# PSUM rearranged into one MLP bank and a ring of seven score banks, with the last row tile cut into four column chunks

A Trainium2 kernel in raw Bass, reviewed for correctness before it was run.

## The reference

~~~python
import numpy as np
import jax
import jax.numpy as jnp
def _softmax(x, axis=-1):
    return jax.nn.softmax(x, axis=axis)
def _gelu(x):
    return jax.nn.gelu(x, approximate=True)
def _silu(x):
    return jax.nn.silu(x)
def _sigmoid(x):
    return jax.nn.sigmoid(x)
def _layernorm(x, axis=-1, eps=1e-05):
    m = jnp.mean(x, axis=axis, keepdims=True)
    v = jnp.var(x, axis=axis, keepdims=True)
    return (x - m) / jnp.sqrt(v + eps)
def _scatter_add(tgt, idx, src, axis=0):
    return tgt.at[idx].add(src)
def _segment_sum(src, seg, n):
    return jax.ops.segment_sum(src, seg, n)
kernel_name = 'mk_rec_standalone_d1_rec_r8_57d027'
def setup_inputs(seed: int=0):
    np.random.seed(seed)
    _w = jnp.asarray
    def _rec_inputs():
        import jax
        import jax.numpy as jnp
        _rk = jax.random.key(seed)
        r_interactions = jnp.stack([jax.random.randint(jax.random.fold_in(jax.random.fold_in(_rk, 1), 0), (512,), 1, 9997, jnp.int32), jax.random.randint(jax.random.fold_in(jax.random.fold_in(_rk, 1), 1), (512,), 7, 1250, jnp.int32)], axis=1)
        return r_interactions
    r_interactions = _rec_inputs()
    def _L0_rec_setup():
        import jax, jax.numpy as jnp
        import numpy as np
        NUM_USERS = 12500
        NUM_ITEMS = 1250
        USER_DIM = 32
        ITEM_DIM = 32
        H1 = 128
        H2 = 128
        BATCH = 512
        key = jax.random.key(seed)
        ks = jax.random.split(key, 10)
        interactions = jax.random.randint(ks[0], (BATCH, 2), 0, NUM_ITEMS, dtype=jnp.int64)
        users_emb_w = jax.random.normal(ks[1], (NUM_USERS, USER_DIM), dtype=jnp.float32)
        items_emb_w = jax.random.normal(ks[2], (NUM_ITEMS, ITEM_DIM), dtype=jnp.float32)
        d_in = USER_DIM + ITEM_DIM
        w1 = jax.random.normal(ks[3], (H1, d_in), dtype=jnp.float32) / np.sqrt(d_in)
        b1 = jnp.zeros((H1,), dtype=jnp.float32)
        w2 = jax.random.normal(ks[4], (H2, H1), dtype=jnp.float32) / np.sqrt(H1)
        b2 = jnp.zeros((H2,), dtype=jnp.float32)
        head_in = NUM_ITEMS + H2
        w_head = jax.random.normal(ks[5], (NUM_ITEMS, head_in), dtype=jnp.float32) / np.sqrt(head_in)
        b_head = jnp.zeros((NUM_ITEMS,), dtype=jnp.float32)
        return {'interactions': interactions, 'users_emb_w': users_emb_w, 'items_emb_w': items_emb_w, 'w1': w1, 'b1': b1, 'w2': w2, 'b2': b2, 'w_head': w_head, 'b_head': b_head}
    _L0_rec_all = _L0_rec_setup()
    _L0_rec_in = {k: v for k, v in _L0_rec_all.items() if k in ('users_emb_w', 'items_emb_w', 'w1', 'b1', 'w2', 'b2', 'w_head', 'b_head')}
    del _L0_rec_all
    return {'r_interactions': r_interactions, 'L0_rec_users_emb_w': _L0_rec_in['users_emb_w'], 'L0_rec_items_emb_w': _L0_rec_in['items_emb_w'], 'L0_rec_w1': _L0_rec_in['w1'], 'L0_rec_b1': _L0_rec_in['b1'], 'L0_rec_w2': _L0_rec_in['w2'], 'L0_rec_b2': _L0_rec_in['b2'], 'L0_rec_w_head': _L0_rec_in['w_head'], 'L0_rec_b_head': _L0_rec_in['b_head']}
def reference(r_interactions, L0_rec_users_emb_w, L0_rec_items_emb_w, L0_rec_w1, L0_rec_b1, L0_rec_w2, L0_rec_b2, L0_rec_w_head, L0_rec_b_head):
    import jax
    import jax.numpy as jnp
    def _L0_rec_ref(interactions, users_emb_w, items_emb_w, w1, b1, w2, b2, w_head, b_head):
        import jax, jax.numpy as jnp
        import numpy as np
        NUM_USERS = 12500
        NUM_ITEMS = 1250
        USER_DIM = 32
        ITEM_DIM = 32
        H1 = 128
        H2 = 128
        BATCH = 512
        users = interactions[:, 0]
        items = interactions[:, 1]
        all_embed = jnp.concatenate([users_emb_w[users], items_emb_w[items]], axis=1)
        h = jax.nn.relu(all_embed @ w1.T + b1)
        h = jax.nn.relu(h @ w2.T + b2)
        cross = jax.nn.one_hot(items, NUM_ITEMS, dtype=h.dtype)
        head_in = jnp.concatenate([cross, h], axis=1)
        return jax.nn.sigmoid(head_in @ w_head.T + b_head)
    y = _L0_rec_ref(r_interactions, L0_rec_users_emb_w, L0_rec_items_emb_w, L0_rec_w1, L0_rec_b1, L0_rec_w2, L0_rec_b2, L0_rec_w_head, L0_rec_b_head)
    return y
_drawn_inputs = setup_inputs
def setup_inputs(seed=0):
    import zlib
    import numpy as np
    out = dict(_drawn_inputs(seed))
    spreads = {'L0_rec_b1': (0.0, 0.8), 'L0_rec_b2': (0.0, 0.762), 'L0_rec_b_head': (0.0, 0.1)}
    factors = {}
    for name, (base, spread) in spreads.items():
        noise = np.random.default_rng([zlib.crc32(name.encode()), seed]).standard_normal(out[name].shape)
        drawn = base * np.exp(spread * noise) if base else spread * noise
        out[name] = jnp.asarray(drawn.astype(out[name].dtype))
    for name, factor in factors.items():
        out[name] = (out[name] * factor).astype(out[name].dtype)
    return out
~~~

## The kernel before

This version passed the check below.

~~~python
from contextlib import ExitStack
import concourse.bass as bass
from concourse import mybir
ALU = mybir.AluOpType
ACT = mybir.ActivationFunctionType
F32 = mybir.dt.float32
BF16 = mybir.dt.bfloat16
I32 = mybir.dt.int32
P = 128
BANK = 512
WITH_ROW = 1
WARM_UPS = 12
DMA = 16
BIAS_PARTS = 3
def rec_scores_kernel(nc: bass.Bass, interactions: bass.AP, users_emb: bass.AP, items_emb: bass.AP, item_rows: bass.AP,
                      mlp_weights: bass.AP, head_h: bass.AP, b_head: bass.AP, out: bass.AP):
    B = interactions.shape[0]
    T = B // P
    DU = users_emb.shape[1]
    N = head_h.shape[1]
    DI = items_emb.shape[1]
    D = DU + DI
    H = head_h.shape[0]
    BP = b_head.shape[0]
    BC = b_head.shape[1]
    NB = -(-N // BANK)
    cols = [(c * BANK, min(N, (c + 1) * BANK)) for c in range(NB)]
    assert B % P == 0 and H == P and BP * BC == N
    with ExitStack() as ctx:
        def sb(name, shape, dt=F32):
            return ctx.enter_context(nc.sbuf_tensor(name, shape, dt))
        def psum(name, shape):
            return ctx.enter_context(nc.psum_tensor(name, shape, F32))
        def sem(name):
            return ctx.enter_context(nc.semaphore(name))
        index = sb("index", [P, T, 2], I32)
        rows = sb("rows", [P, T, D + N])
        scores = rows[:, :, D:D + N]
        early_emb = sb("early_emb", [P, T, D])
        probs = sb("probs", [P, T, N])
        mlp_w = sb("mlp_w", [P, 2 * H + 2])
        w1T = mlp_w[0:D, 0:H]
        w2T = mlp_w[:, H:2 * H]
        b1 = mlp_w[:, 2 * H:2 * H + 1]
        b2 = mlp_w[:, 2 * H + 1:2 * H + 2]
        head_w = sb("head_w", [H, N])
        bias_raw = sb("bias_raw", [BP, BC])
        bias_rest = sb("bias_rest", [BP, 2, BC])
        bias_part = sb("bias_part", [BP, BIAS_PARTS, BC], BF16)
        bias_rows = sb("bias_rows", [BIAS_PARTS, N], BF16)
        ones = sb("ones", [BIAS_PARTS, P], BF16)
        ident = sb("ident", [P, P])
        warm = sb("warm", [P, 1])
        embT = sb("embT", [D, 2, P])
        h1 = sb("h1", [H, 2, P])
        h2 = sb("h2", [H, 2, P])
        mlp_ps = psum("mlp_ps", [P, 2, BANK])
        score_ps = psum("score_ps", [P, 2 * NB, BANK])
        emb = [rows[:, t, 0:D] if t == WITH_ROW else early_emb[:, t, :] for t in range(T)]
        index_in = sem("index_in")
        weights_in = sem("weights_in")
        head_in = sem("head_in")
        bias_in = sem("bias_in")
        bias_rows_in = [sem(f"bias_rows_in{k}") for k in range(BIAS_PARTS)]
        users_in = [sem(f"users_in{t}") for t in range(T)]
        items_in = [sem(f"items_in{t}") for t in range(T)]
        rows_in = [sem(f"rows_in{t}") for t in range(T)]
        items_in[WITH_ROW] = rows_in[WITH_ROW]
        ident_step = sem("ident_step")
        ones_set = sem("ones_set")
        bias_step = sem("bias_step")
        turned = sem("turned")
        embT_set = sem("embT_set")
        layer1 = sem("layer1")
        h1_set = sem("h1_set")
        layer2 = sem("layer2")
        h2_set = sem("h2_set")
        scored = sem("scored")
        added = sem("added")
        probs_set = sem("probs_set")
        stored = sem("stored")
        out_rows = out.rearrange("(p t) n -> p t n", t=T)
        block = ctx.enter_context(nc.Block())
        @block.sync
        def _(sp):
            sp.dma_start(index[:, :, :], interactions.rearrange("(p t) k -> p t k", t=T)).then_inc(index_in, DMA)
            sp.dma_start(mlp_w[:, :], mlp_weights).then_inc(weights_in, DMA)
            for k in range(BIAS_PARTS):
                sp.wait_ge(bias_step, 1 + 2 * k)
                sp.dma_start(bias_rows[k:k + 1, :], bias_part[:, k, :]).then_inc(bias_rows_in[k], DMA)
            for t in range(T):
                for c, (a, b) in enumerate(cols):
                    sp.wait_ge(probs_set, NB * t + c + 1)
                    sp.dma_start(out_rows[:, t, a:b], probs[:, t, a:b]).then_inc(stored, DMA)
            sp.wait_ge(stored, DMA * T * NB)
        @block.gpsimd
        def _(pool):
            pool.memset(ident[:, :], 0.0).then_inc(ident_step, 1)
            pool.wait_ge(ident_step, 1)
            pool.affine_select(out=ident[:, :], in_=ident[:, :], compare_op=ALU.not_equal, fill=1.0,
                               base=0, pattern=[[-1, P]], channel_multiplier=1).then_inc(ident_step, 1)
            pool.wait_ge(index_in, DMA)
            def gather(out, table, t, which, landed):
                pool.indirect_dma_start(
                    out=out, out_offset=None, in_=table,
                    in_offset=bass.IndirectOffsetOnAxis(ap=index[:, t, which:which + 1], axis=0)).then_inc(landed, DMA)
            def users(t):
                gather(emb[t][:, 0:DU], users_emb, t, 0, users_in[t])
            def items(t):
                gather(emb[t][:, DU:D], items_emb, t, 1, items_in[t])
            def whole_rows(t):
                gather(rows[:, t, DU:D + N], item_rows, t, 1, rows_in[t])
            users(0)
            items(0)
            whole_rows(1)
            users(1)
            whole_rows(0)
            for t in range(2, T):
                users(t)
                items(t)
                whole_rows(t)
        @block.tensor
        def _(pe):
            def turn(t):
                pe.wait_ge(users_in[t], DMA)
                pe.wait_ge(items_in[t], DMA)
                pe.transpose(mlp_ps[0:D, t % 2, 0:P], emb[t], ident[:, :]).then_inc(turned, 1)
            def first(t):
                pe.wait_ge(embT_set, t + 1)
                pe.matmul(mlp_ps[:, t % 2, 0:P], w1T, embT[:, t % 2, :], start=True, stop=True).then_inc(layer1, 1)
            def second(t):
                pe.wait_ge(h1_set, t + 1)
                pe.matmul(mlp_ps[:, t % 2, 0:P], w2T, h1[:, t % 2, :], start=True, stop=True).then_inc(layer2, 1)
            def bias(t, c):
                a, b = cols[c]
                if t >= 2:
                    pe.wait_ge(added, NB * (t - 2) + c + 1)
                pe.matmul(score_ps[:, NB * (t % 2) + c, 0:b - a], ones[:, :], bias_rows[:, a:b],
                          start=True, stop=False)
            def score(t, c):
                a, b = cols[c]
                if c == 0:
                    pe.wait_ge(h2_set, t + 1)
                pe.matmul(score_ps[:, NB * (t % 2) + c, 0:b - a], h2[:, t % 2, :], head_w[:, a:b],
                          start=False, stop=True).then_inc(scored, 1)
            def keep_warm(n):
                for _ in range(n):
                    pe.matmul(score_ps[:, 2 * NB - 1, 0:P], ident[:, :], ident[:, :], start=True, stop=True)
            pe.wait_ge(ident_step, 2)
            keep_warm(WARM_UPS)
            pe.wait_ge(weights_in, DMA)
            turn(0)
            keep_warm(1)
            pe.wait_ge(ones_set, 1)
            for k in range(BIAS_PARTS):
                pe.wait_ge(bias_rows_in[k], DMA)
            bias(0, 0)
            bias(0, 1)
            first(0)
            keep_warm(2)
            bias(0, 2)
            bias(1, 0)
            second(0)
            keep_warm(2)
            bias(1, 1)
            bias(1, 2)
            turn(1)
            pe.wait_ge(head_in, DMA)
            for t in range(T):
                if t >= 2:
                    bias(t, 0)
                score(t, 0)
                if t + 1 < T:
                    first(t + 1)
                if t >= 2:
                    bias(t, 1)
                score(t, 1)
                if t + 1 < T:
                    second(t + 1)
                if t >= 2:
                    bias(t, 2)
                score(t, 2)
                if t + 2 < T:
                    turn(t + 2)
        @block.vector
        def _(dve):
            dve.memset(ones[:, :], 1.0).then_inc(ones_set, 1)
            dve.wait_ge(bias_in, DMA)
            rest = bias_raw[:, :]
            for k in range(BIAS_PARTS):
                dve.tensor_copy(bias_part[:, k, :], rest).then_inc(bias_step, 1)
                if k < BIAS_PARTS - 1:
                    dve.wait_ge(bias_step, 2 * k + 1)
                    dve.tensor_tensor(bias_rest[:, k, :], rest, bias_part[:, k, :], ALU.subtract).then_inc(bias_step, 1)
                    dve.wait_ge(bias_step, 2 * k + 2)
                    rest = bias_rest[:, k, :]
            def relu1(t):
                dve.wait_ge(layer1, t + 1)
                dve.tensor_scalar(h1[:, t % 2, :], mlp_ps[:, t % 2, 0:P], b1, 0.0, ALU.add, ALU.max).then_inc(h1_set, 1)
            def add(t, c):
                a, b = cols[c]
                dve.wait_ge(scored, NB * t + c + 1)
                dve.tensor_tensor(scores[:, t, a:b], score_ps[:, NB * (t % 2) + c, 0:b - a],
                                  scores[:, t, a:b], ALU.add).then_inc(added, 1)
            dve.wait_ge(weights_in, DMA)
            relu1(0)
            for t in range(T):
                if t + 1 < T:
                    relu1(t + 1)
                dve.wait_ge(rows_in[t], DMA)
                for c in range(NB):
                    add(t, c)
        @block.scalar
        def _(act):
            act.dma_start(bias_raw[:, :], b_head).then_inc(bias_in, DMA)
            act.dma_start(head_w[:, :], head_h).then_inc(head_in, DMA)
            act.wait_ge(ident_step, 2)
            act.activation(warm[:, :], ident[:, 0:1], ACT.Sigmoid)
            def copy_embT(t):
                act.wait_ge(turned, t + 1)
                act.activation(embT[:, t % 2, :], mlp_ps[0:D, t % 2, 0:P], ACT.Copy).then_inc(embT_set, 1)
            def relu2(t):
                act.wait_ge(layer2, t + 1)
                act.activation(h2[:, t % 2, :], mlp_ps[:, t % 2, 0:P], ACT.Relu, bias=b2).then_inc(h2_set, 1)
            def sigmoid(t, c):
                a, b = cols[c]
                act.wait_ge(added, NB * t + c + 1)
                act.activation(probs[:, t, a:b], scores[:, t, a:b], ACT.Sigmoid).then_inc(probs_set, 1)
            act.wait_ge(weights_in, DMA)
            copy_embT(0)
            relu2(0)
            copy_embT(1)
            for t in range(T):
                if t + 1 < T:
                    relu2(t + 1)
                if t + 2 < T:
                    copy_embT(t + 2)
                for c in range(NB):
                    sigmoid(t, c)
def kernel(r_interactions, L0_rec_users_emb_w, L0_rec_items_emb_w, L0_rec_w1, L0_rec_b1, L0_rec_w2, L0_rec_b2,
           L0_rec_w_head, L0_rec_b_head):
    import numpy as np
    import concourse.bacc as bacc
    from concourse.bass_utils import run_bass_kernel_spmd
    n_items = L0_rec_items_emb_w.shape[0]
    hidden, d_in = L0_rec_w1.shape
    headT = np.ascontiguousarray(np.transpose(L0_rec_w_head))
    item_rows = np.concatenate([L0_rec_items_emb_w, headT[0:n_items]], axis=1)
    mlp_weights = np.zeros((hidden, 2 * hidden + 2), dtype=L0_rec_w1.dtype)
    mlp_weights[0:d_in, 0:hidden] = np.transpose(L0_rec_w1)
    mlp_weights[:, hidden:2 * hidden] = np.transpose(L0_rec_w2)
    mlp_weights[:, 2 * hidden] = L0_rec_b1
    mlp_weights[:, 2 * hidden + 1] = L0_rec_b2
    spread = max(p for p in range(1, 129) if n_items % p == 0)
    arrays = {
        "interactions": np.ascontiguousarray(r_interactions),
        "users_emb": np.ascontiguousarray(L0_rec_users_emb_w),
        "items_emb": np.ascontiguousarray(L0_rec_items_emb_w),
        "item_rows": np.ascontiguousarray(item_rows),
        "mlp_weights": mlp_weights,
        "head_h": np.ascontiguousarray(headT[n_items:]),
        "b_head": np.ascontiguousarray(np.reshape(L0_rec_b_head, (spread, n_items // spread))),
    }
    nc = bacc.Bacc("TRN2", target_bir_lowering=False, num_devices=1)
    args = [nc.dram_tensor(name, a.shape, mybir.dt.from_np(a.dtype), kind="ExternalInput").ap()
            for name, a in arrays.items()]
    out = nc.dram_tensor("item_probs", (r_interactions.shape[0], n_items), F32, kind="ExternalOutput").ap()
    rec_scores_kernel(nc, *args, out)
    ran = run_bass_kernel_spmd(nc, [arrays], core_ids=[0])
    return ran.results[0]["item_probs"]
~~~

## The change

The MLP of each row tile is a serial chain of transpose, first layer and second layer, so one PSUM bank can serve it if each writer waits for the previous reader. The freed bank goes to the scores, which become a ring of seven banks indexed by a running chunk number. The bias matmul of tile 2's first chunk can then be issued before the main loop. The last tile is cut at 512, 900 and 1100, so that the closing add, sigmoid and store handle smaller pieces and the tail of the kernel is shorter.

~~~diff
--- before.py
+++ after.py
@@ -8,8 +8,9 @@
 I32 = mybir.dt.int32
 P = 128
 BANK = 512
 WITH_ROW = 1
+SCORE_BANKS = 7
 WARM_UPS = 12
 DMA = 16
 BIAS_PARTS = 3
 def rec_scores_kernel(nc: bass.Bass, interactions: bass.AP, users_emb: bass.AP, items_emb: bass.AP, item_rows: bass.AP,
@@ -22,10 +23,13 @@
     D = DU + DI
     H = head_h.shape[0]
     BP = b_head.shape[0]
     BC = b_head.shape[1]
-    NB = -(-N // BANK)
-    cols = [(c * BANK, min(N, (c + 1) * BANK)) for c in range(NB)]
+    whole = [(a, min(N, a + BANK)) for a in range(0, N, BANK)]
+    cuts = [0, 512, 900, 1100, N]
+    cols = [whole] * (T - 1) + [list(zip(cuts[:-1], cuts[1:]))]
+    start = [len(whole) * t for t in range(T)]
+    chunks = start[-1] + len(cols[-1])
     assert B % P == 0 and H == P and BP * BC == N
     with ExitStack() as ctx:
         def sb(name, shape, dt=F32):
             return ctx.enter_context(nc.sbuf_tensor(name, shape, dt))
@@ -53,10 +57,10 @@
         warm = sb("warm", [P, 1])
         embT = sb("embT", [D, 2, P])
         h1 = sb("h1", [H, 2, P])
         h2 = sb("h2", [H, 2, P])
-        mlp_ps = psum("mlp_ps", [P, 2, BANK])
-        score_ps = psum("score_ps", [P, 2 * NB, BANK])
+        mlp_ps = psum("mlp_ps", [P, BANK])
+        score_ps = psum("score_ps", [P, SCORE_BANKS, BANK])
         emb = [rows[:, t, 0:D] if t == WITH_ROW else early_emb[:, t, :] for t in range(T)]
         index_in = sem("index_in")
         weights_in = sem("weights_in")
         head_in = sem("head_in")
@@ -88,12 +92,12 @@
             for k in range(BIAS_PARTS):
                 sp.wait_ge(bias_step, 1 + 2 * k)
                 sp.dma_start(bias_rows[k:k + 1, :], bias_part[:, k, :]).then_inc(bias_rows_in[k], DMA)
             for t in range(T):
-                for c, (a, b) in enumerate(cols):
-                    sp.wait_ge(probs_set, NB * t + c + 1)
+                for c, (a, b) in enumerate(cols[t]):
+                    sp.wait_ge(probs_set, start[t] + c + 1)
                     sp.dma_start(out_rows[:, t, a:b], probs[:, t, a:b]).then_inc(stored, DMA)
-            sp.wait_ge(stored, DMA * T * NB)
+            sp.wait_ge(stored, DMA * chunks)
         @block.gpsimd
         def _(pool):
             pool.memset(ident[:, :], 0.0).then_inc(ident_step, 1)
             pool.wait_ge(ident_step, 1)
@@ -123,30 +127,33 @@
         def _(pe):
             def turn(t):
                 pe.wait_ge(users_in[t], DMA)
                 pe.wait_ge(items_in[t], DMA)
-                pe.transpose(mlp_ps[0:D, t % 2, 0:P], emb[t], ident[:, :]).then_inc(turned, 1)
+                if t >= 1:
+                    pe.wait_ge(h2_set, t)
+                pe.transpose(mlp_ps[0:D, 0:P], emb[t], ident[:, :]).then_inc(turned, 1)
             def first(t):
                 pe.wait_ge(embT_set, t + 1)
-                pe.matmul(mlp_ps[:, t % 2, 0:P], w1T, embT[:, t % 2, :], start=True, stop=True).then_inc(layer1, 1)
+                pe.matmul(mlp_ps[:, 0:P], w1T, embT[:, t % 2, :], start=True, stop=True).then_inc(layer1, 1)
             def second(t):
                 pe.wait_ge(h1_set, t + 1)
-                pe.matmul(mlp_ps[:, t % 2, 0:P], w2T, h1[:, t % 2, :], start=True, stop=True).then_inc(layer2, 1)
+                pe.matmul(mlp_ps[:, 0:P], w2T, h1[:, t % 2, :], start=True, stop=True).then_inc(layer2, 1)
             def bias(t, c):
-                a, b = cols[c]
-                if t >= 2:
-                    pe.wait_ge(added, NB * (t - 2) + c + 1)
-                pe.matmul(score_ps[:, NB * (t % 2) + c, 0:b - a], ones[:, :], bias_rows[:, a:b],
+                a, b = cols[t][c]
+                n = start[t] + c
+                if n >= SCORE_BANKS:
+                    pe.wait_ge(added, n - SCORE_BANKS + 1)
+                pe.matmul(score_ps[:, n % SCORE_BANKS, 0:b - a], ones[:, :], bias_rows[:, a:b],
                           start=True, stop=False)
             def score(t, c):
-                a, b = cols[c]
+                a, b = cols[t][c]
                 if c == 0:
                     pe.wait_ge(h2_set, t + 1)
-                pe.matmul(score_ps[:, NB * (t % 2) + c, 0:b - a], h2[:, t % 2, :], head_w[:, a:b],
+                pe.matmul(score_ps[:, (start[t] + c) % SCORE_BANKS, 0:b - a], h2[:, t % 2, :], head_w[:, a:b],
                           start=False, stop=True).then_inc(scored, 1)
             def keep_warm(n):
                 for _ in range(n):
-                    pe.matmul(score_ps[:, 2 * NB - 1, 0:P], ident[:, :], ident[:, :], start=True, stop=True)
+                    pe.matmul(score_ps[:, SCORE_BANKS - 1, 0:P], ident[:, :], ident[:, :], start=True, stop=True)
             pe.wait_ge(ident_step, 2)
             keep_warm(WARM_UPS)
             pe.wait_ge(weights_in, DMA)
             turn(0)
@@ -163,24 +170,20 @@
             second(0)
             keep_warm(2)
             bias(1, 1)
             bias(1, 2)
+            bias(2, 0)
             turn(1)
             pe.wait_ge(head_in, DMA)
             for t in range(T):
-                if t >= 2:
-                    bias(t, 0)
-                score(t, 0)
-                if t + 1 < T:
-                    first(t + 1)
-                if t >= 2:
-                    bias(t, 1)
-                score(t, 1)
-                if t + 1 < T:
-                    second(t + 1)
-                if t >= 2:
-                    bias(t, 2)
-                score(t, 2)
+                for c in range(len(cols[t])):
+                    if start[t] + c >= SCORE_BANKS:
+                        bias(t, c)
+                    score(t, c)
+                    if c == 0 and t + 1 < T:
+                        first(t + 1)
+                    if c == 1 and t + 1 < T:
+                        second(t + 1)
                 if t + 2 < T:
                     turn(t + 2)
         @block.vector
         def _(dve):
@@ -195,21 +198,21 @@
                     dve.wait_ge(bias_step, 2 * k + 2)
                     rest = bias_rest[:, k, :]
             def relu1(t):
                 dve.wait_ge(layer1, t + 1)
-                dve.tensor_scalar(h1[:, t % 2, :], mlp_ps[:, t % 2, 0:P], b1, 0.0, ALU.add, ALU.max).then_inc(h1_set, 1)
+                dve.tensor_scalar(h1[:, t % 2, :], mlp_ps[:, 0:P], b1, 0.0, ALU.add, ALU.max).then_inc(h1_set, 1)
             def add(t, c):
-                a, b = cols[c]
-                dve.wait_ge(scored, NB * t + c + 1)
-                dve.tensor_tensor(scores[:, t, a:b], score_ps[:, NB * (t % 2) + c, 0:b - a],
+                a, b = cols[t][c]
+                dve.wait_ge(scored, start[t] + c + 1)
+                dve.tensor_tensor(scores[:, t, a:b], score_ps[:, (start[t] + c) % SCORE_BANKS, 0:b - a],
                                   scores[:, t, a:b], ALU.add).then_inc(added, 1)
             dve.wait_ge(weights_in, DMA)
             relu1(0)
             for t in range(T):
                 if t + 1 < T:
                     relu1(t + 1)
                 dve.wait_ge(rows_in[t], DMA)
-                for c in range(NB):
+                for c in range(len(cols[t])):
                     add(t, c)
         @block.scalar
         def _(act):
             act.dma_start(bias_raw[:, :], b_head).then_inc(bias_in, DMA)
@@ -217,15 +220,15 @@
             act.wait_ge(ident_step, 2)
             act.activation(warm[:, :], ident[:, 0:1], ACT.Sigmoid)
             def copy_embT(t):
                 act.wait_ge(turned, t + 1)
-                act.activation(embT[:, t % 2, :], mlp_ps[0:D, t % 2, 0:P], ACT.Copy).then_inc(embT_set, 1)
+                act.activation(embT[:, t % 2, :], mlp_ps[0:D, 0:P], ACT.Copy).then_inc(embT_set, 1)
             def relu2(t):
                 act.wait_ge(layer2, t + 1)
-                act.activation(h2[:, t % 2, :], mlp_ps[:, t % 2, 0:P], ACT.Relu, bias=b2).then_inc(h2_set, 1)
+                act.activation(h2[:, t % 2, :], mlp_ps[:, 0:P], ACT.Relu, bias=b2).then_inc(h2_set, 1)
             def sigmoid(t, c):
-                a, b = cols[c]
-                act.wait_ge(added, NB * t + c + 1)
+                a, b = cols[t][c]
+                act.wait_ge(added, start[t] + c + 1)
                 act.activation(probs[:, t, a:b], scores[:, t, a:b], ACT.Sigmoid).then_inc(probs_set, 1)
             act.wait_ge(weights_in, DMA)
             copy_embT(0)
             relu2(0)
@@ -234,9 +237,9 @@
                 if t + 1 < T:
                     relu2(t + 1)
                 if t + 2 < T:
                     copy_embT(t + 2)
-                for c in range(NB):
+                for c in range(len(cols[t])):
                     sigmoid(t, c)
 def kernel(r_interactions, L0_rec_users_emb_w, L0_rec_items_emb_w, L0_rec_w1, L0_rec_b1, L0_rec_w2, L0_rec_b2,
            L0_rec_w_head, L0_rec_b_head):
     import numpy as np
~~~

## The check

The check is the build for the chip, then a run in the instruction-level simulator with its race detector on. The run must end, and the outputs must be finite and agree with the reference within bounds. The ways it can end:

A. it passes
B. a data race: two accesses to the same memory (SBUF, PSUM or DRAM) that nothing orders, a PSUM bank conflict among them
C. a semaphore race: a wait that different increments can meet, or an increment or clear that is not ordered with a wait and can change what the wait sees
D. deadlock or hang: instructions wait on each other for ever, whether the build finds the cycle, the simulator stops, or the run times out
E. NaN or inf turns up in an output or on the way
F. wrong values: finite, but they differ from the reference by more than the check allows
G. a read of memory that was never written or still holds another tile's data, or an access out of bounds
H. the build refuses the kernel: no space, an operand or instruction that the hardware rules do not allow, or a check of the builder such as low-precision accumulation
I. the chip stops the program with an error

## The review, before the run

The numbers are T = 4 and N = 1250. `whole` has three chunks, and the last tile has four: 0–512, 512–900, 900–1100 and 1100–1250. `start` is [0, 3, 6, 9] and `chunks` is 13. Every chunk has at most 512 fp32 columns, so each fits one bank. `mlp_ps` takes one bank and `score_ps` seven, which fills the eight exactly, as before.

**`mlp_ps`, now one bank: the place that deserves the least trust.**
- PE writes it in the order turn(0), first(0), second(0), turn(1), first(1), second(1), and so on. No turn(t+1) is issued before second(t).
- `first(t)` waits `embT_set, t + 1`, so ACT's copy has finished reading the transpose.
- `second(t)` waits `h1_set, t + 1`, so DVE's relu1 has finished.
- `turn(t)` has the new `pe.wait_ge(h2_set, t)`, so relu2(t-1) has finished reading second(t-1).
- Every change of owner is ordered. No two engines access the bank at the same time, so the same-bank collision described in the Trainium skill's PSUM page cannot occur.

**Score ring.**
- Banks by chunk are t0: 0, 1, 2; t1: 3, 4, 5; t2: 6, 0, 1; t3: 2, 3, 4, 5.
- Chunk n reuses the bank of chunk n-7, and `pe.wait_ge(added, n - SCORE_BANKS + 1)` waits for exactly that add. Chunk 7 waits for 1 and chunk 12 for 6.
- DVE alone increments `added`, in chunk order, so each value names one chunk.
- `bias`, `score` and `add` all compute the same bank, `(start[t] + c) % SCORE_BANKS`.

**Accumulation groups.**
- Seven bias groups (n = 0..6) are opened before the loop. The loop issues `bias` only when `start[t] + c >= SCORE_BANKS`, so each chunk gets exactly one.
- `keep_warm` writes bank 6 with `start=True`. Its last call precedes `bias(2, 0)`, which opens bank 6, so it wipes no open group. By the skill's PSUM page a start clears bits in its own bank only.

**Deadlock, traced through the loop.**
- t=0: turn(2) needs `h2_set` 2. That is relu2(1), ACT's first loop instruction, and it needs only second(1), already issued.
- t=1: second(2) needs relu1(2), which follows add(0,·). Scores 0–2 are already issued. turn(3) needs relu2(2), which follows sigmoid(0,·).
- t=2: first(3) needs copy_embT(3), which ACT places before sigmoid(1,·). bias(2,1) needs `added` 1. second(3) needs relu1(3), which follows add(1,·), and those wait for `scored` 4–6, already issued.
- t=3: biases wait for `added` 3–6, all from tiles 0 and 1. score(3,0) needs relu2(3), which needs second(3), already issued.
- No cycle exists. Pool's gathers wait only on the identity step and `index_in`.

**SBUF pairs.**
- `embT` slot t%2: copy_embT(t) waits turn(t), which follows first(t-2) on PE.
- `h1`: relu1(t) waits first(t), which follows second(t-2).
- `h2`: relu2(t) waits second(t), issued after score(t-1,1) and hence after all of score(t-2,·).
- `rows` and `probs` have a slot per tile and are not reused.

**Counts.**
- `scored`, `added` and `probs_set` each reach 13, and the waits in `add`, `sigmoid` and the store loop use `start[t] + c + 1`, at most 13.
- `stored` gets 13 × 16 = 208 and the final wait is `DMA * chunks` = 208.

**Indices and leftovers.**
- The four cuts cover 0–1250 without gap or overlap, in the bias, head, add, sigmoid and store alike.
- bf16 bias slices start at bytes 1800 and 2200, which are element-aligned.
- All uses of `NB` are replaced. The list `start` does not clash with the keyword `start=True`.

**Numerics.** Each output column still gets the three-part bias, the h2 product and the gathered row; only the column grouping changes. Activation functions are unchanged.

The remaining doubt is an unstated simulator or build rule about the extra open group or the extra wait before a transpose. Earlier code already had six open groups and longer runs of waits.

Chances: A 94%, B 2%, C 0.5%, D 1%, E 0.3%, F 0.7%, G 0.5%, H 0.8%, I 0.2%.

Forecast: A

## The result

The version passed the check.

## An earlier try

An earlier version of this change failed with a data race:

~~~text
PsumBankConflict: PSUM bank conflict (core 0): Activation READ(mlp_ps) and the earlier PE WRITE(mlp_ps) both use PSUM bank 0, partitions 0-31, and nothing orders them: the earlier instruction is PE instruction #28 and engine Activation is only synchronized with PE instructions through #22. Two engines may not access one 2048-byte PSUM bank within the same 32-partition quadrant at the same time, reads included and whether or not their bytes overlap (here partitions 0-63 on PE and 0-127 on Activation): the bank is one single-ported RAM per partition and the hardware does not arbitrate. On trn2 the NEFF runs to completion and NRT reports TRAINIUM_NC_ERROR_TYPE_PSUM_COLLISION (NRT_EXEC_COMPLETED_WITH_ERR, code 1004), a colliding read can return corrupted data and a colliding Activation or DVE write is mostly dropped; measured for every pairing of a PE write, an Activation read or write and a DVE read or write in one block, clean across quadrants and across banks. Order the two with a semaphore wait, or put them on different banks. (neuron-cc's scheduler fences such pairs, in a pass concourse does not run; Tile serializes the accesses to each PSUM bank.)
[cut]
~~~

From that version to this one:

~~~diff
--- before.py
+++ after.py
@@ -128,6 +128,8 @@
             def turn(t):
                 pe.wait_ge(users_in[t], DMA)
                 pe.wait_ge(items_in[t], DMA)
+                if t >= 1:
+                    pe.wait_ge(h2_set, t)
                 pe.transpose(mlp_ps[0:D, 0:P], emb[t], ident[:, :]).then_inc(turned, 1)
             def first(t):
                 pe.wait_ge(embT_set, t + 1)
~~~

## Why

**The single MLP bank.** The earlier try settles this place. It differs from this version only by `if t >= 1:` and `pe.wait_ge(h2_set, t)` in `turn`, and it failed with a PSUM bank conflict on `mlp_ps`.

The tool names "PE instruction #28" and says Activation is "only synchronized with PE instructions through #22". Counting transposes and matmuls from 1 and leaving out waits:
- Twelve warm-ups are #1–12, `turn(0)` is #13, and one warm-up is #14.
- `bias(0, 0)` and `bias(0, 1)` are #15–16, `first(0)` is #17, and two warm-ups are #18–19.
- `bias(0, 2)` and `bias(1, 0)` are #20–21, and `second(0)` is #22.
- Two warm-ups and three biases are #23–27, and `turn(1)` is #28.

The partitions agree. PE's 0–63 are the `0:D` rows of a transpose, and Activation's 0–127 are the whole read of `relu2`, not the `0:D` read of `copy_embT`. So `relu2(0)`, released by `second(0)` through `layer2`, could still be reading, or not yet have read, when `turn(1)` wrote. Without the wait, `turn(1)` waits only for its gathers.

With the wait, `h2_set` must reach 1, which is the increment of `relu2(0)`. The other handovers were already ordered: `first(t)` waits `embT_set`, and `second(t)` waits `h1_set`.

Later trips need the wait too. `turn(2)` follows `score(0, 0)`, which waits only for `h2_set` 1, while `relu2(1)` gives 2. `turn(3)` stands likewise one short. The message, as printed here, names only the first trip.

**The new wait closes no cycle.** On ACT, `relu2(0)` stands before `copy_embT(1)`, and in the loop `relu2(t + 1)` stands before `copy_embT(t + 2)`. With either pair swapped, ACT would wait for a transpose that PE holds back until the `relu2` behind it. That is not run.

**The score ring.** Chunk n takes bank n % 7, and `pe.wait_ge(added, n - SCORE_BANKS + 1)` asks for the add of chunk n-7. The values are 1 to 6 for chunks 7 to 12.

A second chain gives the same order. `score(2, 0)` waits for `relu2(2)`, which ACT issues after `sigmoid(0, 2)`, so `added` is then at least 3. `score(3, 0)` likewise implies `added` of at least 6. Read from the code, an off-by-one in the ring wait might therefore stay hidden in this order; not run.

**Opening each group.** `bias(2, 0)` stands after the last `keep_warm`, which also writes bank 6 with `start=True`. Placed before it, the bias of chunk 6 would be overwritten in columns 0–127. Elsewhere in the bank its written-bits would be cleared, so `score` would replace the bias instead of adding to it. On a chip that would give wrong values; not run.

The loop's test `start[t] + c >= SCORE_BANKS` leaves out exactly the seven chunks opened before it.

**Counts.** There are 13 chunks, so `scored`, `added` and `probs_set` each end at 13. `stored` ends at 208, which is `DMA * chunks`. The cuts 0, 512, 900, 1100 and 1250 leave no gap.

**Not settled.** Neither run of the change shown here has the ring wait, the cuts or the place of `bias(2, 0)` altered. Whether the change makes the kernel faster is not shown.

## On a chip

The pass says nothing of time, so whether the ring and the smaller last chunks pay for the wait now added before each later transpose is open; nothing shown measures it. On bank safety, the Trainium skill's page "PSUM — Partial Sum Buffer" says the hardware does not arbitrate, so a chip run rests on the same semaphore waits in the code.

## The review in hindsight

The review forecast a pass, and the deciding step was right. It called the single MLP bank "the place that deserves the least trust" and went through each change of owner. It gave the wait in `turn` its exact job: "so relu2(t-1) has finished reading second(t-1)". The earlier try, which lacks just that wait, failed at just that handover.

It also did the check that such a wait calls for, tracing `turn(2)` and `turn(3)` against ACT's order to rule out a cycle. For `keep_warm` it checked the order against `bias(2, 0)` and did not rely on the bank being spare.

One thing could have gone further. It described the ring wait as correct but did not notice that the `h2_set` waits already imply the same order through ACT's sigmoids. This does not affect the forecast.

## What to carry to other kernels

When a double buffer in PSUM becomes a single one, list every reader of the bank and find, for the very next writer, a wait on that reader's semaphore; a wait that came late enough for two banks can be one trip short for one. Here one missing wait before a transpose was a bank conflict between PE and ScalarE. After adding such a wait, check that the engine which satisfies it does not first wait for the instruction now held back.
